# A change to a kernel

A Trainium2 kernel in raw Bass. Each change is traced through the code before it is run; then its result is given, and at the end why.

## The inputs

From the reference program:

~~~python
kernel_name = 'mk_gnn_preln_d2_gnn_r8_1de512'
~~~

The reference program's inputs, by name, type and shape:

~~~text
x: float32 [6250, 64]
src: int32 [200000]
dst: int32 [200000]
edge_type_32: int32 [200000]
edge_weight: float32 [200000]
L0_gnn_weight: float32 [4, 64, 64]
L0_gnn_w_comp: float32 [32, 4]
L0_gnn_bias: float32 [64]
L1_gnn_W1_l: float32 [64, 32]
L1_gnn_b1: float32 [32]
L1_gnn_W1_r: float32 [64, 32]
L1_gnn_W2_l: float32 [32, 64]
L1_gnn_b2: float32 [64]
L1_gnn_W2_r: float32 [32, 64]
~~~

## The kernel

This version passes the check below. Parts that the changes do not touch are left out, as marked.

~~~python
from contextlib import ExitStack
import concourse.bass as bass
from concourse import mybir
def gnn_kernel(nc, x, src, dst, etype, weight_e, w_basis, w_comp, bias,
               w1_l, b1, w1_r, w2_l, b2, w2_r, out):
    f32, bf16, i32, u32 = mybir.dt.float32, mybir.dt.bfloat16, mybir.dt.int32, mybir.dt.uint32
    f16, f8 = mybir.dt.float16, mybir.dt.float8e4
    ALU, ACT, AX = mybir.AluOpType, mybir.ActivationFunctionType, mybir.AxisListType.X
    P = 128
    N, D = x.shape
    E = src.shape[0]
    NB, NR = w_basis.shape[0], w_comp.shape[0]
    HID = w1_l.shape[1]
    EPS = 1e-5
    TPG = 4
    WIN = 24
    U = 8
    SUB = 128
    BLK = -(-E // (P * SUB))
    FULL_T = E // SUB
    REST = E - FULL_T * SUB
    GROUPS = -(-(-(-E // SUB)) // (TPG * U)) * U
    STEPS = GROUPS // U
    GB = P // TPG
    GALL = BLK * GB
    TALL = BLK * P
    NBLK = -(-N // P)
    NREST = N - (NBLK - 1) * P
    ACCW = NBLK * P + WIN
    XMAX = -(-N // WIN)
    XN = N // P
    XREST = N - XN * P
    KEYS_AFTER = 2
    XH = (XN + 2) // 2
    ST = U * TPG
    PAD = 1_000_000
    WD = 8
    WCOL = WD * NBLK
    WVIS = 3
    WPS = 2 * U
    NW = WPS * STEPS
    WP, WC = 112, NW // 112
    HW = WPS // 2
    HDST = HW * WD
    HALVES = 2 * STEPS
    EXACT = 16
    CH = 8
    FULLC = HALVES // CH
    RESTH = HALVES - FULLC * CH
    NBUF = 3
    TRIPS = FULLC // NBUF
    H3W = 3 * HID + 1
    HROW = 112
    assert XN + 1 == NBLK and 0 < XREST < P and NR * TPG == P and D == 64 and WP * WC == NW and NW * WD == NBLK * P
    assert CH * HDST == 512 and TRIPS * NBUF == FULLC and RESTH > 0
    tables = [nc.dram_tensor(f"table{k}", (N, D), f32).ap() for k in range(3)]
    meta_dram = nc.dram_tensor("meta_dram", (2, GALL), i32).ap()
    tiles_dram = nc.dram_tensor("tiles_dram", (2, TALL), f32).ap()
    keys_dram = nc.dram_tensor("keys_dram", (TALL, SUB * 2), f32).ap()
    start_dram = nc.dram_tensor("start_dram", (NW,), i32).ap()
    types_dram = nc.dram_tensor("types_dram", ((STEPS + 2) * ST * SUB,), i32).ap()
    early_dram = nc.dram_tensor("early_dram", (HALVES + 4, HROW, HDST), f32).ap()
    a_dram = nc.dram_tensor("a_dram", (HALVES + 3, P, NBLK * HDST // 2), bf16).ap()
    with ExitStack() as ctx:
        def sb(name, shape, dt):
            return ctx.enter_context(nc.sbuf_tensor(name, shape, dt))
        def sem(name):
            return ctx.enter_context(nc.semaphore(name))
        a_words = CH * NBLK * HDST // 4
        arena_rows = sb("arena_rows", [P, a_words], f32)
        def in_arena(arena, n, dt):
            return arena[:, n * TALL:(n + 1) * TALL].bitcast(dt)
        dst_rows, src_rows, wgt_rows = (in_arena(arena_rows, n, dt).rearrange("p (b e) -> p b e", e=SUB)
                                        for n, dt in enumerate((i32, i32, f32)))
        edge_rows_f = sb("edge_rows_f", [P, 2, BLK, SUB], f32)
        dst_rows_f, src_rows_f = edge_rows_f[:, 0, :, :], edge_rows_f[:, 1, :, :]
        arena_cols = sb("arena_cols", [P, a_words], f32)
        dst_rel, src_cols, wgt_cols = (in_arena(arena_cols, n, f32) for n in range(3))
        arena_coef = sb("arena_coef", [P, (STEPS + 1) * ST * NB], f32)
        low_high = sb("low_high", [P, 3, 16], f32)
        low_high_t = sb("low_high_t", [BLK, 2, GB], f32)
        meta_t = sb("meta_t", [BLK, 2, GB], i32)
        tables_i = sb("tables_i", [33, 2 * GALL], i32)
        meta = tables_i[0:1, :].rearrange("p (k g) -> p k g", k=2)
        starts = tables_i[32:33, 0:NW]
        shift = sb("shift", [P, XMAX], f32)
        types = sb("types", [P, U * SUB], i32)
        types_hot = sb("types_hot", [P, U * SUB], bf16)
        no_type = sb("no_type", [64, ((STEPS + 2) * ST * SUB - E) // 64], i32)
        thr_i = sb("thr_i", [P, WC], i32)
        thr = sb("thr", [P, 3, WC], f32)
        tile_cnt = sb("tile_cnt", [P, WC], f32)
        tile_cnt_i = sb("tile_cnt_i", [P, WC], i32)
        edge_cnt = sb("edge_cnt", [P, WC], f32)
        start_i = sb("start_i", [P, WC], i32)
        arena_win = sb("arena_win", [P, NW + WVIS * (P + WCOL) + WCOL // 2], f32)
        win_used = [0]
        def in_arena_win(n, dt):
            win_used[0] += n
            return arena_win[:, win_used[0] - n:win_used[0]].bitcast(dt)
        wbase = in_arena_win(NW, f32)
        iota_l = sb("iota_l", [P, P], f16)
        iota_q = sb("iota_q", [P, WCOL], f16)
        keys = sb("keys", [P, WPS, WVIS, 2], f32)
        key_rel = sb("key_rel", [P, 2, 2, WVIS], f32)
        row_hot = in_arena_win(WVIS * P, bf16).rearrange("p (j v c) -> p j v c", j=2, v=WVIS)
        col_hot = in_arena_win(WVIS * WCOL, bf16).rearrange("p (j v c) -> p j v c", j=2, v=WVIS)
        above = in_arena_win(WCOL // 2, bf16)
        a_half = edge_rows_f[:, :, :, :].rearrange("p a b e -> p (a b e)")[:, 0:NBLK * HDST // 2].bitcast(f8).rearrange(
            "p (h b d) -> p h b d", h=2, b=NBLK)
        above_sum = sb("above_sum", [P, NW], f32)
        base_bc = above_sum[:, 0:GALL].bitcast(i32)
        neg_exact = sb("neg_exact", [P, 1], f32)
        faults = sb("faults", [P, 8], f32)
        fault_i = sb("fault_i", [1, 1], i32)
        ones = sb("ones", [P, 1], f32)
        from_parts = sb("from_parts", [H3W, HID + 1], f32)
        rel_i = sb("rel_i", [P, 1], i32)
        rel_of_p = sb("rel_of_p", [P, 1], f32)
        comp_f = sb("comp_f", [P, TPG * NB], f32)
        comp_r = sb("comp_r", [P, TPG * NB], f32)
        comp_parts = sb("comp_parts", [P, 3, TPG * NB], bf16)
        ident = sb("ident", [P, P], f32)
        iota_i = sb("iota_i", [P, WIN], i32)
        iota = sb("iota", [P, WIN], f32)
        idx = sb("idx", [P, U, TPG], i32)
        rows = sb("rows", [P, U, TPG, D], f32)
        hot = sb("hot", [P, 2, TPG, WIN], f32)
        wts = sb("wts", [P, 2, TPG, NB, WIN], f32)
        x_rel = sb("x_rel", [P, TPG], f32)
        x_hot = sb("x_hot", [P, TPG, WIN], f32)
        x_wts = sb("x_wts", [P, TPG, NB, WIN], f32)
        acc = sb("acc", [P, 2, ACCW], f32)
        keys_all = arena_coef[:, 0:2 * TALL].rearrange("p (b e k) -> p b e k", e=SUB, k=2)
        scratch = arena_coef[:, 2 * TALL:3 * TALL]
        wbase_i = arena_coef[:, 3 * TALL:3 * TALL + NW].bitcast(i32)
        iota_w_i = arena_coef[:, 3 * TALL + NW:3 * TALL + NW + WCOL].bitcast(i32)
        iota_l_i = arena_coef[:, 3 * TALL + NW + WCOL:3 * TALL + NW + WCOL + P].bitcast(i32)
        tile_high = arena_win[:, NW:NW + TALL]
        shift_i = arena_rows[:, a_words - XMAX:a_words].bitcast(i32)
        rows_flat = rows[:, :, :, :].rearrange("p u t d -> p (u t d)")
        blk_of_i = arena_cols[:, 0:TALL].bitcast(i32)
        tiles_t = rows_flat[0:BLK, 0:2 * P].rearrange("p (k t) -> p k t", k=2)
        key_rows = arena_rows[0:WP, 0:WC * SUB * 2].rearrange("p (c f) -> p c f", f=SUB * 2)
        norm_mid = arena_rows[:, 0:NBLK * D].rearrange("p (j d) -> p j d", d=D)
        xb = arena_rows[:, 0:NBLK * D].rearrange("p (b d) -> p b d", d=D)
        PW = (NBLK * H3W + 1) // 2
        parts1 = arena_rows[:, NBLK * D:NBLK * D + PW].bitcast(bf16)[:, 0:NBLK * H3W].rearrange(
            "p (b c) -> p b c", c=H3W)
        sums_st = acc[:, 1, 0:NBUF * 512].rearrange("p (n c) -> p n c", n=NBUF)
        hid_t = acc[0:HID, 1, NBUF * 512:(NBUF + 1) * 512]
        hid_at = (NBUF + 1) * 512
        hid_c, rest_c = (acc[:, 1, hid_at + n * 4 * HID:hid_at + (n + 1) * 4 * HID].rearrange(
            "p (q c) -> p q c", c=HID) for n in range(2))
        parts_at = hid_at + 8 * HID
        early_ld = acc[:, 1, parts_at + PW:parts_at + PW + NBUF * 512].rearrange("p (n c) -> p n c", n=NBUF)
        parts2 = acc[:, 1, parts_at:parts_at + PW].bitcast(bf16)[:, 0:NBLK * H3W].rearrange(
            "p (b c) -> p b c", c=H3W)
        node_rows_a = sb("node_rows_a", [P, XN + 2, D], f32)
        xa = node_rows_a[:, 0:NBLK, :]
        g_rows = node_rows_a[:, 0:NBLK, :]
        NT = FULL_T + 1
        tile_rows = node_rows_a[0:1, :, :].rearrange("p j d -> p (j d)")[:, 0:2 * NT].rearrange(
            "p (k t) -> p k t", k=2)
        xc = sb("xc", [P, NBLK, D], f32)
        right1 = xc[:, 0:NBLK, 0:HID]
        centred = edge_rows_f[:, :, :, :].rearrange("p a b e -> p (a b e)")[:, 0:NBLK * D].rearrange(
            "p (b d) -> p b d", d=D)
        blk_used = [NBLK * HDST // 2]
        def in_edge_rows(n):
            blk_used[0] += n
            assert blk_used[0] <= 2 * BLK * SUB
            return edge_rows_f[:, :, :, :].rearrange("p a b e -> p (a b e)")[:, blk_used[0] - n:blk_used[0]]
        blk_x = in_edge_rows(2 * D).rearrange("p (j d) -> p j d", j=2)
        blk_sum = in_edge_rows(4 * P).rearrange("p (j h n) -> p j h n", j=2, h=2)
        blk_rows = in_edge_rows(2 * D).rearrange("p (j d) -> p j d", j=2)
        blk_sq = in_edge_rows(D)
        blk_t = in_edge_rows(2 * P)[0:D, :].rearrange("p (j n) -> p j n", j=2)
        blk_g = in_edge_rows(2 * (HID + 1)).rearrange("p (j d) -> p j d", j=2)
        early_st = in_edge_rows(2 * HDST).rearrange("p (h d) -> p h d", h=2)
        blk_stat = sb("blk_stat", [P, 2, 4], f32)
        eps = sb("eps", [P, 1], f32)
        nodes_i = sb("nodes_i", [1, STEPS - 2], i32)
        stat = sb("stat", [P, 4, NBLK], f32)
        recip_cnt = sb("recip_cnt", [P, NBLK], f32)
        basis_sb = sb("basis_sb", [P, 2, D], f32)
        w1_sb = sb("w1_sb", [D, 2 * HID], f32)
        w2l_sb = sb("w2l_sb", [H3W, D], f32)
        w2r_sb = sb("w2r_sb", [HID, D], f32)
        bias_bc = sb("bias_bc", [P, D], f32)
        b1_bc = sb("b1_bc", [P, HID], f32)
        b2_bc = sb("b2_bc", [P, D], f32)
        ps = ctx.enter_context(nc.psum_tensor("ps", [P, 8, 512], f32))
        blk_banks = [(ps[:, 6, :], ps[:, 7, :]), (ps[:, 0, :], ps[:, 1, :])]
        early_ps = ps[0:H3W, 7, 0:HDST]
        coef = ps[:, 2, ST * NB:2 * ST * NB].rearrange("p (t b) -> p t b", b=NB)
        s_pad = sem("s_pad")
        s_dst = sem("s_dst")
        s_src = sem("s_src")
        s_wgt = sem("s_wgt")
        s_xa = sem("s_xa")
        mid_ready = sem("mid_ready")
        squared = sem("squared")
        s_comp = sem("s_comp")
        s_consts = sem("s_consts")
        types_stored = sem("types_stored")
        types_loaded = sem("types_loaded")
        pool_consts = sem("pool_consts")
        dve_step = sem("dve_step")
        from_parts_step = sem("from_parts_step")
        rows_cast = sem("rows_cast")
        keys_ready = sem("keys_ready")
        keys_stored = sem("keys_stored")
        low_high_ready = sem("low_high_ready")
        low_high_tr = sem("low_high_tr")
        tiles_ready = sem("tiles_ready")
        tiles_stored = sem("tiles_stored")
        tile_high_back = sem("tile_high_back")
        tile_rows_back = sem("tile_rows_back")
        meta_ready = sem("meta_ready")
        meta_stored = sem("meta_stored")
        meta_back = sem("meta_back")
        thr_ready = sem("thr_ready")
        tile_signs = sem("tile_signs")
        tile_cnt_ready = sem("tile_cnt_ready")
        key_rows_in = sem("key_rows_in")
        starts_ready = sem("starts_ready")
        starts_stored = sem("starts_stored")
        starts_back = sem("starts_back")
        tr_done = sem("tr_done")
        dst_copied = sem("dst_copied")
        cols_copied = sem("cols_copied")
        comp_ready = sem("comp_ready")
        types_hot_ready = sem("types_hot_ready")
        coef_mm = sem("coef_mm")
        coef_done = sem("coef_done")
        var_ready = sem("var_ready")
        std_ready = sem("std_ready")
        table_rows_ready = sem("table_rows_ready")
        table_stored = sem("table_stored")
        idx_ready = sem("idx_ready")
        idx_ready_sage = sem("idx_ready_sage")
        gathers_begun = sem("gathers_begun")
        gathered = [sem(f"gathered{u}") for u in range(U)]
        onehot_ready = sem("onehot_ready")
        wts_ready = sem("wts_ready")
        mm_done = sem("mm_done")
        psum_free = sem("psum_free")
        stand_in = sem("stand_in")
        x_step = sem("x_step")
        x_wts_ready = sem("x_wts_ready")
        x_mm_done = sem("x_mm_done")
        sums_ready = sem("sums_ready")
# ... lines 254 to 302 left out
        def node_rows(dram, first, last):
            return dram[first * P:last * P, :].rearrange("(b p) d -> p b d", p=P)
# ... lines 305 to 307 left out
        POOL_CONSTS = 18
        def late_from(c):
            return max(4 * c - 2, 0)
        CONST_DMAS = 16 * (NB + 6 + 3)
        @block.sync
        def _(sp):
# ... lines 314 to 327 left out
            sp.wait_ge(pool_consts, POOL_CONSTS)
            sp.dma_start(types_dram[E:(STEPS + 2) * ST * SUB].rearrange("(a b) -> a b", a=64),
                         no_type[:, :]).then_inc(types_stored, 16)
            def load_types(first_tile):
                rows_t = types_dram[bass.ds(first_tile * SUB, ST * SUB)].rearrange(
                    "(a g t e) -> a t g e", a=1, t=TPG, e=SUB)
                for t in range(TPG):
                    sp.dma_start(types[t * NR:(t + 1) * NR, :].rearrange("p (g e) -> p g e", e=SUB),
                                 rows_t[:, t, :, :].to_broadcast([NR, U, SUB])).then_inc(types_loaded, 16)
# ... lines 337 to 358 left out
            sp.wait_ge(types_hot_ready, 1)
            load_types(ST)
            for h in range(2):
                sp.dma_start(a_dram[HALVES + 1 + h, :, :],
# ... lines 363 to 372 left out
            def load_keys(it, s):
                sp.wait_ge(hots_ready, it * WPS + (s + 1))
                first = sp.snap(regs[s], min_val=0, max_val=FULL_T * SUB + SUB)
                sp.dma_start(keys[:, s, :, :],
                             keys_flat[bass.ds(first * 2, P * WVIS * 2)].rearrange("(p v k) -> p v k", v=WVIS, k=2)
                             ).then_inc(keys_loaded[s], 16)
            def store_half(index, h):
                sp.dma_start(a_dram[bass.ds(index, 1), :, :].rearrange("a p n -> p (a n)"),
                             a_half[:, h, :, :].rearrange("p b d -> p (b d)").bitcast(bf16)).then_inc(a_stored[h], 16)
            def store_early(index, h):
                sp.dma_start(early_dram[bass.ds(index, 1), :, :].rearrange("a p n -> p (a n)"),
                             early_st[0:HROW, h, :]).then_inc(early_stored[h], 16)
            with sp.Fori(0, STEPS) as it:
# ... lines 386 to 394 left out
                sp.wait_ge(types_hot_ready, it + 2)
                load_types((it + 2) * ST)
                sp.wait_ge(win_read, it * WPS + (HW + 2))
                store_half(it * 2 + 1, 0)
# ... lines 399 to 408 left out
            def load_matrix(chunk, buf, halves=CH, first=0):
                src_cols_ = slice(first * HDST // 2, NBLK * HDST // 2)
                sp.dma_start(a_buf[buf][:, 0:halves, :].bitcast(bf16)[:, :, src_cols_],
                             a_dram[bass.ds(chunk * CH + 1, halves), :, src_cols_].rearrange("h p n -> p h n")
                             ).then_inc(a_loaded[buf], 16)
# ... lines 414 to 450 left out
        def _(pool):
# ... lines 452 to 460 left out
            pool.iota(wbase_i[:, :], [[WCOL, NW]], base=0, channel_multiplier=0).then_inc(pool_consts, 1)
            pool.iota(iota_l_i[:, :], [[1, P]], base=0, channel_multiplier=0).then_inc(pool_consts, 1)
            pool.iota(iota_w_i[:, :], [[1, NBLK], [NBLK, WD]], base=0, channel_multiplier=0).then_inc(pool_consts, 1)
            pool.memset(ident[:, :], 0.0).then_inc(pool_consts, 1)
# ... lines 465 to 479 left out
            def gather_group(k, ready, it, u):
                pool.wait_ge(ready, it * U + (GROUPS * max(k - 1, 0) + u + 1))
                pool.wait_ge(mm_done, it * U + (GROUPS * k + u + 1))
                pool.sem_inc(gathers_begun, 1)
                for t in range(TPG):
                    pool.indirect_dma_start(
                        rows[:, u, t, :], None, tables[k],
                        bass.IndirectOffsetOnAxis(ap=idx[:, u, t:t + 1].bitcast(u32), axis=0),
                    ).then_inc(gathered[u], 16)
            def gathers(k, ready):
                with pool.Fori(0, STEPS) as it:
                    for u in range(U):
                        gather_group(k, ready, it, u)
# ... lines 493 to 496 left out
            for c in range(WC):
                pool.indirect_dma_start(
                    key_rows[:, c, :], None, keys_dram,
                    bass.IndirectOffsetOnAxis(ap=tile_cnt_i[0:WP, c:c + 1].bitcast(u32), axis=0),
                ).then_inc(key_rows_in, 16)
# ... lines 502 to 514 left out
        def _(act):
# ... lines 516 to 518 left out
            for t in range(TPG):
                act.dma_start(comp_f[t * NR:(t + 1) * NR, t * NB:(t + 1) * NB], w_comp).then_inc(s_comp, 16)
            for b in range(NB):
                act.dma_start(basis_sb[(b // 2) * D:(b // 2 + 1) * D, b % 2, :], w_basis[b, :, :]).then_inc(s_consts, 16)
            act.dma_start(w1_sb[:, 0:HID], w1_l).then_inc(s_consts, 16)
# ... lines 524 to 534 left out
            def copy_cols(n):
                tile = src_cols if n < 4 else wgt_cols
                q, w = (n % 4) * 512, min(512, TALL - (n % 4) * 512)
                act.wait_ge(tr_done, n + 1)
                act.activation(tile[:, q:q + w], ps[:, n % 6, 0:w], ACT.Copy).then_inc(cols_copied, 1)
# ... lines 540 to 542 left out
            def copy_idx(tile0, u, ready):
                act.activation(idx[:, u, :], src_cols[:, bass.ds(tile0, TPG)], ACT.Copy).then_inc(ready, 1)
# ... lines 545 to 569 left out
            def copy_early(n, it, h):
                act.wait_ge(early_mm, n + 2)
                act.wait_ge(early_stored[h], it * 16 + (16 if h else 32))
                act.sem_inc(copies_begun, 1)
                act.activation(early_st[0:H3W, h, :], early_ps, ACT.Copy).then_inc(early_read, 1)
            def blk_deviation(i, j, b):
                st = blk_stat[:, j, :]
                act.wait_ge(blk_x_ready, i + 1)
                act.sem_inc(copies_begun, 1)
                act.activation(blk_sq[:, :], xb[:, b, :].rearrange("p a d -> p (a d)"), ACT.Copy, scale=-1.0 / D,
                               accum_out=st[:, 0:1]).then_inc(blk_act, 1)
                act.wait_ge(blk_act, i * 2 + 1)
                act.sem_inc(copies_begun, 1)
                act.activation(blk_sq[:, :], xb[:, b, :].rearrange("p a d -> p (a d)"), ACT.Square, bias=st[:, 0:1],
                               accum_out=st[:, 1:2]).then_inc(blk_act, 1)
                act.wait_ge(blk_act, i * 2 + 2)
                act.activation(st[:, 2:3], st[:, 1:2], ACT.Sqrt, bias=eps[:, 0:1], scale=1.0 / D).then_inc(blk_std, 1)
            def blk_transposed(i, j):
                act.wait_ge(blk_tr, i + 1)
                act.activation(blk_t[:, j, :], blk_banks[j][1][0:D, 0:P], ACT.Copy).then_inc(blk_t_ready, 1)
# ... lines 590 to 593 left out
            with act.Fori(0, STEPS) as it:
                for u in range(U):
# ... lines 596 to 619 left out
                    act.wait_ge(mm_done, it * U + (U + u + 1))
                    copy_idx((it + 1) * ST + u * TPG, u, idx_ready)
                act.reg_mov(blk, blk_next)
                act.reg_mov(blk_next, it)
# ... lines 624 to 629 left out
            def copy_sums(n, bank, stage, wide):
                act.wait_ge(conv_mm, n)
                act.activation(sums_st[0:H3W, stage, 0:wide], ps[0:H3W, bank, 0:wide], ACT.Copy).then_inc(conv_read, 1)
            def copy_hidden(n, wide):
                act.wait_ge(hid_tr, n)
                act.activation(hid_t[:, 0:wide], ps[0:HID, 5, 0:wide], ACT.Copy).then_inc(hid_t_ready, 1)
# ... lines 636 to 654 left out
            with act.Else():
                act.wait_ge(var_ready, 2)
                act.activation(stat[:, 3, 0:NBLK], stat[:, 2, 0:NBLK], ACT.Sqrt).then_inc(std_ready, 1)
                for k in (1, 2):
# ... lines 659 to 661 left out
                    with act.Fori(0, STEPS) as it:
                        for u in range(U):
                            act.wait_ge(mm_done, it * U + (GROUPS * k + u + 1))
                            copy_idx(it * ST + u * TPG, u, idx_ready_sage)
                act.wait_ge(table_rows_ready, 4)
                act.dma_start(node_rows(out, 0, NBLK - 1), g_rows[:, 0:NBLK - 1, :]).then_inc(s_out, 16)
# ... lines 668 to 671 left out
        def _(dve):
            def chain(step, base=0):
                done = [0]
                def link(ins):
                    done[0] += 1
                    ins.then_inc(step, 1)
                    dve.wait_ge(step, base + done[0])
                return link
# ... lines 680 to 689 left out
            def norm(rows_in, mid, res, p, n, waits, link):
                st = stat[0:p, :, 0:n]
                link(dve.tensor_reduce(st[:, 0, :], rows_in, axis=AX, op=ALU.add))
                link(dve.tensor_scalar(st[:, 0, :], st[:, 0, :], 1.0 / D, None, ALU.mult))
                mean = st[:, 0, :].unsqueeze(2).to_broadcast([p, n, D])
                link(dve.tensor_tensor(mid, rows_in, mean, ALU.subtract))
# ... lines 696 to 711 left out
            link(dve.tensor_reduce(low_high[:, 2, BLK - 1:BLK], fill_off, axis=AX, op=ALU.max))
            dve.nop().then_inc(low_high_ready, 1)
            dve.wait_ge(s_src, 48)
            blk_of = blk_of_i.rearrange("p (b e) -> p b e", e=SUB)
            dve.tensor_copy(src_rows_f, src_rows)
            link(dve.tensor_single_scalar(blk_of, src_rows, 7, ALU.logical_shift_right))
            dve.nop().then_inc(rows_cast, 1)
            dve.wait_ge(pool_consts, POOL_CONSTS)
            link(dve.tensor_copy(thr[:, 0, :], thr_i[:, :]))
            dve.tensor_scalar(thr[:, 1, :], thr[:, 0, :], float(NBLK), None, ALU.mult)
            link(dve.tensor_scalar(thr[:, 2, :], thr[:, 0, :], -0.5, None, ALU.add))
            dve.nop().then_inc(thr_ready, 1)
            dve.wait_ge(s_xa, 32)
            st = stat[:, :, 0:NBLK]
            halves = [slice(0, XH), slice(XH, NBLK)]
            link(dve.tensor_reduce(st[:, 0, :], xa, axis=AX, op=ALU.add))
            link(dve.tensor_scalar(st[:, 0, :], st[:, 0, :], 1.0 / D, None, ALU.mult))
            for js in halves:
                mean = st[:, 0, js].unsqueeze(2).to_broadcast([P, js.stop - js.start, D])
                dve.tensor_tensor(norm_mid[:, js, :], xa[:, js, :], mean, ALU.subtract).then_inc(mid_ready, 1)
            dve.wait_ge(low_high_tr, 1)
            tr = ps[0:BLK, 6, 0:3 * P].rearrange("b (k n) -> b k n", k=3)
            link(dve.tensor_copy(tiles_t[:, :, :], tr[:, 0:2, :]))
            dve.nop().then_inc(tiles_ready, 1)
            dve.scalar_tensor_tensor(out=keys_all[:, :, :, 0], in0=dst_rows_f, scalar=float(NBLK), in1=blk_of,
                                     op0=ALU.mult, op1=ALU.add)
            link(dve.scalar_tensor_tensor(out=keys_all[:, :, :, 1], in0=blk_of, scalar=-float(P), in1=src_rows_f,
                                          op0=ALU.mult, op1=ALU.add))
            dve.nop().then_inc(keys_ready, 1)
            for h, js in enumerate(halves):
                dve.wait_ge(squared, h + 1)
                link(dve.tensor_reduce(st[:, 1, js], xc[:, js, :], axis=AX, op=ALU.add))
            dve.tensor_scalar(st[:, 2, :], st[:, 1, :], 1.0 / D, EPS, ALU.mult, ALU.add).then_inc(var_ready, 1)
            dve.wait_ge(std_ready, 1)
            link(dve.reciprocal(st[:, 1, :], st[:, 3, :]))
            scale = st[:, 1, :].unsqueeze(2).to_broadcast([P, NBLK, D])
            dve.wait_ge(mid_ready, 2)
            link(dve.scalar_tensor_tensor(out=xc[:, 0:NBLK, :], in0=norm_mid, scalar=0.0, in1=scale,
                                          op0=ALU.max, op1=ALU.mult))
            dve.nop().then_inc(table_rows_ready, 1)
            by_group = tr.rearrange("b k (g t) -> b k g t", t=TPG)
            dve.tensor_reduce(low_high_t[:, 0, :], by_group[:, 0, :, :], axis=AX, op=ALU.min)
            link(dve.tensor_reduce(low_high_t[:, 1, :], by_group[:, 2, :, :], axis=AX, op=ALU.max))
            link(dve.tensor_scalar(low_high_t[:, 0, :], low_high_t[:, 0, :], float(N - 1), None, ALU.min))
            link(dve.tensor_tensor(low_high_t[:, 1, :], low_high_t[:, 1, :], low_high_t[:, 0, :], ALU.subtract))
            link(dve.tensor_scalar(low_high_t[:, 1, :], low_high_t[:, 1, :], 0.0, -(WIN - 1) / 2, ALU.max, ALU.add))
            link(dve.tensor_scalar(low_high_t[:, 1, :], low_high_t[:, 1, :], 1.0 / WIN, None, ALU.mult))
            link(dve.tensor_copy(meta_t[:, :, :], low_high_t[:, :, :]))
            dve.nop().then_inc(meta_ready, 1)
            dve.wait_ge(tile_signs, WC)
            link(dve.tensor_scalar(tile_cnt[:, :], tile_cnt[:, :], 0.5, TALL / 2, ALU.mult, ALU.add))
            link(dve.tensor_copy(tile_cnt_i[:, :], tile_cnt[:, :]))
            dve.nop().then_inc(tile_cnt_ready, 1)
            dve.tensor_copy(iota[:, :], iota_i[:, :])
            dve.tensor_copy(shift[:, :], shift_i[:, :])
            dve.tensor_copy(wbase[:, :], wbase_i[:, :])
            dve.tensor_copy(iota_l[:, :], iota_l_i[:, :])
            dve.tensor_copy(iota_q[:, :], iota_w_i[:, :])
            link(dve.tensor_single_scalar(rel_i[:, :], rel_i[:, :], NR - 1, ALU.bitwise_and))
            link(dve.tensor_copy(rel_of_p[:, :], rel_i[:, :]))
            for n in range(4):
                q, w = n * 512, min(512, TALL - n * 512)
                dve.wait_ge(tr_done, n + 9)
                dve.tensor_copy(dst_rel[:, q:q + w], ps[:, (n + 8) % 6, 0:w]).then_inc(dst_copied, 1)
            dve.wait_ge(dst_copied, 4)
            def count_below(into, a, b, bound, tmp):
                link(dve.tensor_tensor(tmp, a, b, ALU.subtract))
                link(dve.tensor_scalar(tmp, tmp, bound, None, ALU.is_lt, ALU.add, accum_out=into))
            tmp = scratch[:, 0:BLK * (SUB - 1)].rearrange("p (b e) -> p b e", b=BLK)
            count_below(faults[:, 0:1], dst_rows_f[:, :, 1:SUB], dst_rows_f[:, :, 0:SUB - 1], 0.0, tmp)
            dve.wait_ge(tile_rows_back, 16)
            count_below(faults[0:1, 2:3], tile_rows[:, 0, 1:NT], tile_rows[:, 1, 0:NT - 1], 0.0, scratch[0:1, 0:NT - 1])
            dve.wait_ge(meta_back, 32)
            groups_of = dst_rel.rearrange("p (g t) -> p g t", t=TPG)
            link(dve.tensor_tensor(groups_of, groups_of,
                                   base_bc[:, :].unsqueeze(2).to_broadcast([P, GALL, TPG]), ALU.subtract))
            dve.wait_ge(pool_consts, POOL_CONSTS)
            count_below(faults[0:1, 5:6], meta[0:1, 0, 2 * U - 1:(STEPS - 1) * U:U], nodes_i[:, :], 0.0,
                        scratch[0:1, 0:STEPS - 2])
            dve.memset(a_half[:, 1, :, :].rearrange("p b d -> p (b d)").bitcast(bf16), 0.0)
            link(dve.memset(blk_x[:, :, :], 0.0))
            dve.nop().then_inc(blk_zeroed, 1)
            dve.memset(blk_g[:, :, HID:HID + 1], 1.0)
            dve.wait_ge(s_comp, 16 * TPG)
            link(dve.tensor_copy(comp_parts[:, 0, :], comp_f[:, :]))
            link(dve.tensor_tensor(comp_r[:, :], comp_f[:, :], comp_parts[:, 0, :], ALU.subtract))
            link(dve.tensor_copy(comp_parts[:, 1, :], comp_r[:, :]))
            link(dve.tensor_tensor(comp_r[:, :], comp_r[:, :], comp_parts[:, 1, :], ALU.subtract))
            link(dve.tensor_copy(comp_parts[:, 2, :], comp_r[:, :]))
            dve.nop().then_inc(comp_ready, 1)
            dve.wait_ge(key_rows_in, 16 * WC)
            for c in range(WC):
                link(dve.tensor_scalar(scratch[0:WP, 0:SUB], key_rows[:, c, 0:2 * SUB:2], thr[0:WP, 1, c:c + 1], None,
                                       ALU.is_lt, ALU.add, accum_out=edge_cnt[0:WP, c:c + 1]))
            link(dve.scalar_tensor_tensor(out=edge_cnt[0:WP, :], in0=tile_cnt[0:WP, :], scalar=float(SUB),
                                          in1=edge_cnt[0:WP, :], op0=ALU.mult, op1=ALU.add))
            link(dve.tensor_copy(start_i[0:WP, :], edge_cnt[0:WP, :]))
            dve.nop().then_inc(starts_ready, 1)
            dve.wait_ge(starts_back, 16)
            lens = scratch[32:33, 0:NW - 1]
            link(dve.tensor_tensor(lens, starts[:, 1:NW], starts[:, 0:NW - 1], ALU.subtract))
            link(dve.tensor_scalar(lens, lens, float(P * WVIS), None, ALU.is_gt, ALU.add, accum_out=faults[32:33, 3:4]))
            link(dve.tensor_scalar(faults[32:33, 4:5], starts[:, NW - 1:NW], float(E - P * WVIS), None, ALU.is_lt))
            dve.wait_ge(keys_stored, 16)
            dve.wait_ge(table_stored, 32)
            dve.wait_ge(parts_ready, 1)
            dve.wait_ge(s_consts, CONST_DMAS)
            def types_to_hot(n_expr):
                dve.wait_ge(types_loaded, n_expr * (16 * TPG))
                dve.tensor_scalar(types_hot[:, :], types[:, :], rel_of_p[:, 0:1], None,
                                  ALU.is_equal).then_inc(types_hot_ready, 1)
            def coefficients(n_expr, tile0):
                dve.wait_ge(coef_mm, n_expr)
                dve.tensor_tensor(coef,
                                  ps[:, 5, 0:ST * NB].rearrange("p (t b) -> p t b", b=NB),
                                  wgt_cols[:, bass.ds(tile0, ST)].unsqueeze(2).to_broadcast([P, ST, NB]),
                                  ALU.mult).then_inc(coef_done, 1)
            dve.wait_ge(cols_copied, 8)
            types_to_hot(1)
            coefficients(1, 0)
            iota_w = iota[:, :].unsqueeze(1).to_broadcast([P, TPG, WIN])
            def weigh(into, hots, cf):
                return dve.tensor_tensor(into, hots.unsqueeze(2).to_broadcast([P, TPG, NB, WIN]),
                                         cf.unsqueeze(3).to_broadcast([P, TPG, NB, WIN]), ALU.mult)
            x_done = dve.alloc_register("dve_x_done")
            x_steps = dve.alloc_register("dve_x_steps")
# ... lines 838 to 842 left out
            def window_keys(it, u):
                for j in range(2):
                    dve.wait_ge(keys_loaded[2 * u + j], it * 16 + 16)
                dve.tensor_tensor(key_rel[:, u % 2, :, :], keys[:, 2 * u:2 * u + 2, :, 0],
                                  wbase[:, bass.ds(it * WPS + 2 * u, 2)].unsqueeze(2).to_broadcast([P, 2, WVIS]),
                                  ALU.subtract).then_inc(key_rel_ready, 1)
            BLK_STEPS = 7
            def blk_sums(i, j, b, added):
                dve.wait_ge(psum_free, added)
                dve.tensor_copy(blk_sum[:, j, :, :], acc[:, :, b]).then_inc(blk_summed, 1)
            def blk_done(i, j, n):
                return n if j else i * BLK_STEPS + n
            def blk_layer(n, i, j, b):
                if n == 0:
                    dve.wait_ge(blk_mm, i + 1)
                    dve.tensor_tensor(blk_rows[:, j, :], blk_banks[j][0][:, 0:D], bias_bc[:, :],
                                      ALU.add).then_inc(blk_step[j], 1)
                else:
                    dve.wait_ge(x_loaded[j], 16 if j else i * 16 + 16)
                    dve.wait_ge(blk_step[j], blk_done(i, j, 1))
                    dve.scalar_tensor_tensor(out=xb[:, b, :].rearrange("p a d -> p (a d)"), in0=blk_rows[:, j, :],
                                             scalar=0.0, in1=blk_x[:, j, :], op0=ALU.max, op1=ALU.add
                                             ).then_inc(blk_x_ready, 1)
            def blk_norm(i, j, b):
                st = blk_stat[:, j, :]
                dve.wait_ge(blk_std, i + 1)
                dve.reciprocal(st[:, 3:4], st[:, 2:3]).then_inc(blk_step[j], 1)
                dve.tensor_scalar(blk_rows[:, j, :], xb[:, b, :].rearrange("p a d -> p (a d)"), st[:, 0:1], 0.0,
                                  ALU.add, ALU.max).then_inc(blk_normed, 1)
            def blk_split(n, i, j, b):
                rstd, g = blk_stat[:, j, 3:4], blk_g[:, j, 0:HID]
                hi_one, mid_, lo = (parts1[:, b, a:z].rearrange("p a c -> p (a c)")
                                    for a, z in ((0, HID + 1), (HID + 1, 2 * HID + 1), (2 * HID + 1, H3W)))
                left, right = (blk_banks[j][0][:, D + q * HID:D + (q + 1) * HID] for q in range(2))
                if n == 0:
                    dve.wait_ge(blk_w1_mm, i + 1)
                    if j == 0:
                        dve.wait_ge(parts_ready, i + 1)
                dve.wait_ge(blk_step[j], blk_done(i, j, 2 + n))
                if n == 0:
                    dve.scalar_tensor_tensor(out=right1[:, b, :].rearrange("p a c -> p (a c)"), in0=right,
                                             scalar=rstd, in1=b1_bc[:, :], op0=ALU.mult, op1=ALU.add)
                    ins = dve.tensor_scalar(g, left, rstd, None, ALU.mult)
                elif n == 1:
                    ins = dve.tensor_copy(hi_one, blk_g[:, j, :])
                elif n == 2:
                    ins = dve.tensor_tensor(g, g, hi_one[:, 0:HID], ALU.subtract)
                elif n == 3:
                    ins = dve.tensor_copy(mid_, g)
                elif n == 4:
                    ins = dve.tensor_tensor(g, g, mid_, ALU.subtract)
                else:
                    ins = dve.tensor_copy(lo, g)
                ins.then_inc(blk_step[j] if n < 5 else parts_ready, 1)
            blk = dve.alloc_register("dve_blk")
            blk_next = dve.alloc_register("dve_blk_next")
            dve.reg_mov(blk, 0)
            dve.reg_mov(blk_next, 0)
            def window_hots(it, u, j):
                b = bass.ds(dve.snap(blk, min_val=0, max_val=NBLK - 2), 1)
                dve.wait_ge(win_mm, it * WPS + (2 * u + j + 1))
                for v in range(WVIS):
                    dve.tensor_scalar(row_hot[:, j, v, :], iota_l[:, :], keys[:, 2 * u + j, v, 1:2], None,
                                      ALU.is_equal)
                    if (j, v) == (0, 0):
                        dve.wait_ge(key_rel_ready, it * U + (u + 1))
                    if (u, j) == (1, 1) and v < 2:
                        blk_layer(v, it, 0, b)
                    if (u, j, v) == (3, 1, 1):
                        blk_norm(it, 0, b)
                    if (u, j) == (6, 1):
                        blk_split(v, it, 0, b)
                    if (u, j) == (7, 0):
                        blk_split(3 + v, it, 0, b)
                    ins = dve.tensor_scalar(col_hot[:, j, v, :], iota_q[:, :], key_rel[:, u % 2, j, v:v + 1], None,
                                            ALU.is_equal)
                ins.then_inc(hots_ready, 1)
            def aggregate(k):
                parts, nb = (P, 2) if k == 0 else (D, 1)
                dve.reg_mov(prev, 0)
                dve.memset(ps[:, 1, 0:2 * WIN], 0.0).then_inc(stand_in, 1)
                dve.wait_ge(stand_in, k + 1)
                if k == 0:
                    dve.sem_inc(psum_free, 1)
                def add_sums(slot, base, i_expr):
                    into = acc[0:parts, 0:nb, bass.ds(base, WIN)]
                    dve.wait_ge(mm_done, i_expr + (GROUPS * k + U))
                    dve.wait_ge(psum_free, i_expr + (GROUPS + 1) * k + 1)
                    dve.tensor_tensor(into, into, ps[0:parts, slot, 0:nb * WIN].rearrange("p (b w) -> p b w", w=WIN),
                                      ALU.add).then_inc(psum_free, 1)
                with dve.Fori(0, STEPS) as it:
                    dve.load(regs[0:U], meta[0:1, 0, bass.ds(it * U, U)])
                    dve.load(regs[U:2 * U], meta[0:1, 1, bass.ds(it * U, U)])
                    for u in range(U):
                        i = it * U + u
                        tile0 = it * (U * TPG) + u * TPG
                        extra = dve.snap(regs[U + u], min_val=0, max_val=XMAX - 1)
                        if k == 0 and u == 0:
                            types_to_hot(it + 2)
                        if k == 0 and u == 0:
                            b = dve.snap(blk, min_val=0, max_val=NBLK - 2)
                            blk_sums(it, 0, bass.ds(b * P, P), i + 1)
                        if k == 0:
                            window_keys(it, u)
                        rel = dst_rel[:, bass.ds(tile0, TPG)]
                        cf = coef[:, u * TPG:(u + 1) * TPG, :]
                        if k == 0 and u == 0:
                            dve.wait_ge(coef_done, it + 1)
                        dve.tensor_tensor(hot[:, u % 2, :, :], iota_w, rel.unsqueeze(2).to_broadcast([P, TPG, WIN]),
                                          ALU.is_equal).then_inc(onehot_ready if k == 0 else wts_ready, 1)
                        with dve.If(extra > 0):
                            dve.reg_mov(x_base, regs[u])
                            with dve.Fori(0, extra) as j:
                                dve.tensor_scalar(x_rel[:, :], rel, shift[:, bass.ds(j, 1)], None,
                                                  ALU.add).then_inc(x_step, 1)
                                dve.wait_ge(x_step, dve.snap(x_steps) + 1)
                                ins = dve.tensor_tensor(x_hot[:, :, :], iota_w,
                                                        x_rel[:, :].unsqueeze(2).to_broadcast([P, TPG, WIN]),
                                                        ALU.is_equal)
# ... lines 962 to 983 left out
                        if k == 0 and u == U - 1:
                            dve.wait_ge(wts_ready, i + 1)
                            coefficients(it + 2, (it + 1) * ST)
                        if k == 0 and u == 0:
                            dve.wait_ge(blk_summed, it + 1)
# ... lines 989 to 1013 left out
            def banks(width, p=P):
                return ps[0:p, 0:-(-NBLK // 8), :].rearrange("p k (b d) -> p (k b) d", d=D)[:, 0:NBLK, 0:width]
            def per_node(v, w):
                return v.unsqueeze(2).to_broadcast([P, NBLK, w])
            def per_feature(v, w):
                return v.unsqueeze(1).to_broadcast([P, NBLK, w])
            def transposed(n, p, into):
                for q in range(-(-NBLK // 4)):
                    w = min(4, NBLK - 4 * q) * P
                    dve.wait_ge(node_mm, n + q + 1)
                    dve.tensor_copy(into[:, q * 512:q * 512 + w], ps[0:p, q % 8, 0:w]).then_inc(ps_read, 1)
            NQ = -(-NBLK // 4)
            xb_v, g_v, xc_v = xb[:, :, :], g_rows, xc[:, 0:NBLK, :]
            def general():
# ... lines 1028 to 1046 left out
                dve.wait_ge(node_mm, 3 + NQ)
                link(dve.tensor_scalar(recip_cnt[:, :].unsqueeze(2), banks(HID + 1)[:, :, HID:HID + 1], 1.0, None,
                                       ALU.max))
                link(dve.reciprocal(recip_cnt[:, :], recip_cnt[:, :]))
                hid = g_v[:, :, 0:HID]
                link(dve.tensor_tensor(hid, banks(HID), per_node(recip_cnt[:, :], HID), ALU.mult))
                link(dve.tensor_tensor(hid, hid, right1, ALU.add))
                link(dve.tensor_scalar(hid, hid, 0.0, None, ALU.max))
                dve.nop().then_inc(table_rows_ready, 1)
                dve.nop().then_inc(node_in, 1)
# ... lines 1057 to 1068 left out
            CHUNK_STEPS = 11
            def hidden(c, blk0, w):
# ... lines 1071 to 1075 left out
                dve.wait_ge(sums_mm, c + 1)
                link(dve.tensor_scalar(rc.unsqueeze(2), sums[:, :, HID:HID + 1], 1.0, None, ALU.max))
                dve.sem_inc(recip_begun, 1)
                link(dve.reciprocal(rc, rc))
                link(dve.tensor_tensor(hid, sums[:, :, 0:HID], rc.unsqueeze(2).to_broadcast([P, w, HID]), ALU.mult))
                link(dve.tensor_tensor(hid, hid, right1[:, bass.ds(blk0, w), :], ALU.add))
                dve.tensor_scalar(hid, hid, 0.0, None, ALU.max).then_inc(hid_ready, 1)
                dve.wait_ge(hid_ready, c + 1)
                link(dve.tensor_copy(hi, hid))
# ... lines 1085 to 1092 left out
            def output(e, blk0, w):
                res = g_rows[:, bass.ds(blk0, w), :]
                dve.wait_ge(out_mm, e + 1)
                dve.tensor_tensor(res, ps[:, 4, 0:w * D].rearrange("p (q c) -> p q c", c=D),
                                  recip_cnt[:, bass.ds(blk0, w)].unsqueeze(2).to_broadcast([P, w, D]),
                                  ALU.mult).then_inc(out_step, 1)
                dve.wait_ge(out_step, e + 1)
                dve.tensor_tensor(res, res, xb[:, bass.ds(blk0, w), :], ALU.add).then_inc(out_ready, 1)
            def dense():
                dve.memset(parts2[:, :, HID:HID + 1], 1.0).then_inc(parts2_ready, 1)
                hidden(0, NBLK - 1, 1)
                with dve.Fori(0, TRIPS) as it:
                    for n in range(NBUF):
                        hidden(it * NBUF + (n + 1), it * (-NBUF * 4) + (FULLC - 1 - n) * 4, 4)
                with dve.Fori(0, TRIPS) as it:
                    for n in range(NBUF):
                        output(it * NBUF + n, it * (NBUF * 4) + n * 4, 4)
                output(FULLC, NBLK - 1, 1)
            aggregate(0)
            dve.wait_ge(faults_mm, 1)
            link(dve.tensor_scalar(faults[0:1, 6:7], ps[0:1, 2, 0:1], 1.0, None, ALU.min))
            link(dve.tensor_copy(fault_i[:, :], faults[0:1, 6:7]))
            dve.nop().then_inc(fault_known, 1)
# ... lines 1116 to 1122 left out
        def _(pe):
# ... lines 1124 to 1143 left out
            def type_rows(n_expr, done_before):
                pe.wait_ge(types_hot_ready, n_expr)
                if done_before is not None:
                    pe.wait_ge(coef_done, done_before)
                for g in range(U):
                    for part in range(3):
                        ins = pe.matmul(ps[:, 5, g * TPG * NB:(g + 1) * TPG * NB],
                                        types_hot[:, g * SUB:(g + 1) * SUB], comp_parts[:, part, :],
                                        start=part == 0, stop=part == 2)
                ins.then_inc(coef_mm, 1)
            def window(it, u, j):
                pe.wait_ge(hots_ready, it * WPS + (WPS + 2 * u + j + 1))
                pe.wait_ge(win_read, it * WPS + (2 * u + j + 1))
                for v in range(WVIS):
                    ins = pe.matmul(ps[:, 3 + j, 0:WCOL], row_hot[:, j, v, :], col_hot[:, j, v, :],
                                    start=v == 0, stop=v == WVIS - 1)
                ins.then_inc(win_mm, 1)
            pe.wait_ge(comp_ready, 1)
            type_rows(1, None)
            x_seen = pe.alloc_register("pe_x_seen")
            pe.reg_mov(x_seen, 0)
            regs = [pe.alloc_register(f"pe_extra{n}") for n in range(U)]
            def products(slot, hots, weights, k, u):
                for t in range(TPG):
                    if k:
                        ins = pe.matmul(ps[0:D, slot, 0:WIN], rows[:, u, t, :], hots[:, t, :],
                                        start=t == 0, stop=t == TPG - 1)
                        continue
                    for half in range(2):
                        ins = pe.matmul(ps[half * D:(half + 1) * D, slot, 0:2 * WIN], rows[:, u, t, :],
                                        weights[:, t, 2 * half:2 * half + 2, :].rearrange("p b w -> p (b w)"),
                                        start=t == 0, stop=t == TPG - 1)
                return ins
            def blk_products(i, j):
                pe.wait_ge(blk_summed, i + 1)
                for h in range(2):
                    ins = pe.matmul(blk_banks[j][0][:, 0:D], blk_sum[:, j, h, :], basis_sb[:, h, :],
                                    start=h == 0, stop=h == 1)
                ins.then_inc(blk_mm, 1)
            def blk_transpose(i, j, read=2 * STEPS + 1):
                if j == 0:
                    pe.wait_ge(early_read, read)
                pe.wait_ge(blk_normed, i + 1)
                pe.sem_inc(pe_waited, 1)
                pe.transpose(blk_banks[j][1][0:D, 0:P], blk_rows[:, j, :], ident[:, :]).then_inc(blk_tr, 1)
            def blk_times_w1(i, j):
                pe.wait_ge(blk_t_ready, i + 1)
                pe.matmul(blk_banks[j][0][:, D:2 * D], blk_t[:, j, :], w1_sb[:, :],
                          start=True, stop=True).then_inc(blk_w1_mm, 1)
            def early_sums(n, h, second):
                if not second:
                    pe.wait_ge(early_read, n + 1)
                    pe.sem_inc(pe_waited, 1)
                for b in range(NBLK // 2, NBLK) if second else range(NBLK // 2):
                    ins = pe.matmul(early_ps, parts1[:, b, :], a_half[:, h, b, :],
                                    start=b == 0, stop=b == NBLK - 1)
                if second:
                    ins.then_inc(early_mm, 1)
# ... lines 1202 to 1240 left out
            def from_sums(wide, rhs):
                for b in range(NBLK):
                    for h in range(len(rhs)):
                        k_rows = rhs[h].shape[0]
                        ins = pe.matmul(ps[:, b // 8, (b % 8) * D:(b % 8) * D + wide],
                                        acc[0:k_rows, h, b * P:(b + 1) * P], rhs[h],
                                        start=h == 0, stop=h == len(rhs) - 1)
                ins.then_inc(node_mm, 1)
            def transposes(tile, wide, read_before):
                for b in range(NBLK):
                    if b % 4 == 0 and b // 4 >= 8:
                        pe.wait_ge(ps_read, read_before + b // 4 - 7)
                    ins = pe.transpose(ps[0:wide, b // 4 % 8, (b % 4) * P:(b % 4 + 1) * P], tile[:, b, 0:wide],
                                       ident[:, :])
                    if b % 4 == 3 or b == NBLK - 1:
                        ins.then_inc(node_mm, 1)
            def from_transposed(p, rhs):
                for b in range(NBLK):
                    ins = pe.matmul(ps[:, b // 8, (b % 8) * D:(b % 8 + 1) * D], acc[0:p, 1, b * P:(b + 1) * P], rhs,
                                    start=True, stop=True)
                ins.then_inc(node_mm, 1)
            def dense_begins(n):
                pe.wait_ge(conv_read, n)
                pe.sem_inc(pe_waited, 1)
            def dense(buf, bank, blocks, lo, hi, parts):
                for q in range(lo, hi):
                    b, halves = blocks[q]
                    ins = pe.matmul(ps[0:H3W, bank, 0:halves * HDST], parts[:, b, :],
                                    a_buf[buf][:, 0:halves, b * HDST:(b + 1) * HDST],
                                    start=q == 0, stop=q == len(blocks) - 1)
                if hi == len(blocks):
                    ins.then_inc(conv_mm, 1)
            def times(done, stage, w, weights, wide, early=None):
                for q in range(w):
                    cols = slice(q * P, (q + 1) * P)
                    ins = pe.matmul(ps[:, 4, q * D:q * D + wide], sums_st[0:H3W, stage, cols], weights,
                                    start=True, stop=early is None)
                    if early is not None:
                        ins = pe.matmul(ps[:, 4, q * D:q * D + wide], early_ld[0:H3W, early, cols], weights,
                                        start=False, stop=True)
                ins.then_inc(done, 1)
            def sums_hidden(e):
                pe.wait_ge(conv_read, e + (NBUF + 1))
                early = e % NBUF if 0 < e < FULLC else None
                if early is not None:
                    pe.wait_ge(early_loaded[early], 16 * ((e - 1) // NBUF + 1))
                times(sums_mm, (e - 1) % NBUF if e else 0, 4 if e else 1, from_parts[:, :], HID + 1, early)
            def transpose_hidden(e):
                pe.wait_ge(hid_ready, e + 1)
                for q in range(4 if e else 1):
                    ins = pe.transpose(ps[0:HID, 5, q * P:(q + 1) * P], hid_c[:, q, :], ident[:, :])
                ins.then_inc(hid_tr, 1)
            def times_w2r(e):
                pe.wait_ge(hid_t_ready, e + 1)
                for q in range(4 if e else 1):
                    ins = pe.matmul(ps[:, 6, q * D:(q + 1) * D], hid_t[:, q * P:(q + 1) * P], w2r_sb[:, :],
                                    start=True, stop=True)
                ins.then_inc(root_mm, 1)
            def sums_out(f, stage, w):
                pe.wait_ge(conv_read, f + (NBUF + FULLC + 2))
                if not (isinstance(f, int) and f == 0):
                    pe.wait_ge(out_ready, f)
                times(out_mm, stage, w, w2l_sb[:, :], D)
# ... lines 1304 to 1361 left out
            NQ = -(-NBLK // 4)
# ... lines 1363 to 1395 left out
_INS = ['x', 'src', 'dst', 'edge_type_32', 'edge_weight', 'L0_gnn_weight', 'L0_gnn_w_comp', 'L0_gnn_bias',
        'L1_gnn_W1_l', 'L1_gnn_b1', 'L1_gnn_W1_r', 'L1_gnn_W2_l', 'L1_gnn_b2', 'L1_gnn_W2_r']
def kernel(**inputs):
# ... lines 1399 to 1404 left out
    for name in _INS:
        a = _np.ascontiguousarray(inputs[name])
        arrays[f"in_{name}"] = a
        args.append(nc.dram_tensor(f"in_{name}", a.shape, _mybir.dt.from_np(a.dtype), kind="ExternalInput").ap())
    args.append(nc.dram_tensor("out_0", tuple(inputs['x'].shape), _mybir.dt.float32, kind="ExternalOutput").ap())
# ... lines 1410 to 1413 left out
~~~

## The check

Each version is built for the chip and then run in the instruction-level simulator with its race detector on. The run must end, and the outputs must be finite and agree with the reference within bounds. A version can fail by a data race, a semaphore race, a deadlock, NaN or inf, wrong values, a read of memory that it has not written, or a refusal by the build. The simulator fills memory that was never written with NaN and refuses most reads of bytes that still belong to an earlier tile. The race detector takes semaphore waits and drains, with what follows from them, as order. Queue order serves between TensorE's matmuls and transposes, except in the row-tile case below; on another engine it does not order a compute instruction's write after an earlier compute instruction's read, whatever the distance. It also counts as data races, when nothing orders them, two engines on one PSUM bank and 32-partition quadrant, reads included; two matmuls from different row tiles of one tiling mode into one bank and quadrant; and two Pool instructions in which different Q7 cores both read or both write the same 16 partitions, the cores being counted from each operand's start partition. A wait on an engine's compute instruction covers its earlier compute instructions. Most reads of SBUF or PSUM bytes last written under another tensor's name are refused, padding included.

## Change 1, to the kernel above

~~~diff
--- before.py
+++ after.py
@@ -99,7 +99,6 @@
             win_used[0] += n
             return arena_win[:, win_used[0] - n:win_used[0]].bitcast(dt)
         wbase = in_arena_win(NW, f32)
-        iota_l = sb("iota_l", [P, P], f16)
         iota_q = sb("iota_q", [P, WCOL], f16)
         keys = sb("keys", [P, WPS, WVIS, 2], f32)
         key_rel = sb("key_rel", [P, 2, 2, WVIS], f32)
@@ -194,6 +193,7 @@
         blk_banks = [(ps[:, 6, :], ps[:, 7, :]), (ps[:, 0, :], ps[:, 1, :])]
         early_ps = ps[0:H3W, 7, 0:HDST]
         coef = ps[:, 2, ST * NB:2 * ST * NB].rearrange("p (t b) -> p t b", b=NB)
+        iota_l = ps[:, 2, 2 * ST * NB:2 * ST * NB + P]
         s_pad = sem("s_pad")
         s_dst = sem("s_dst")
         s_src = sem("s_src")
~~~

### Trace

1. The diff has two hunks.
 - Hunk 1 removes the SBUF tensor `iota_l`, [P, P] f16.
 - Hunk 2 defines `iota_l` as `ps[:, 2, 2 * ST * NB:2 * ST * NB + P]`, an f32 view in PSUM bank 2. The writer `dve.tensor_copy(iota_l[:, :], iota_l_i[:, :])` and the reader in `window_hots` keep their text. No semaphore changes.

2. Sizes. ST = U*TPG = 32. `weights[:, t, 2 * half:2 * half + 2, :]` with two halves gives NB = 4. So ST*NB = 128, `coef` occupies columns 128..255 of bank 2, and `iota_l` occupies 256..383. These are 128 f32 values on all 128 partitions, inside the 512-column bank. The two views are disjoint, and there is no out-of-bounds access.

3. Is the operand legal? VectorE writes f32, a 4-byte dtype, from an int32 SBUF source; the Trainium skill's PSUM page allows 4-byte writes by VectorE. `row_hot` is then produced by `tensor_scalar` with one PSUM tensor input and an SBUF pointer scalar `keys[..., 1:2]`, output bf16 in SBUF. One tensor input from PSUM is allowed. Values 0..127 are exact in f32. No refusal follows from this.

4. Who else uses bank 2 before the loop? The column transposes go through rotating banks. ACT's `copy_cols(n)` does `act.wait_ge(tr_done, n + 1)` and reads `ps[:, n % 6, 0:w]`. For n = 2 that is bank 2, columns 0..511. The vector side reads `ps[:, (n + 8) % 6, 0:w]` after `dve.wait_ge(tr_done, n + 9)`. For n = 0 that is bank 8 % 6 = 2 with w = min(512, TALL) = 512, since four chunks of 512 are needed for TALL. So transpose batches 2 and 8 both write all of bank 2, columns 256..383 included.

5. Where does the `iota_l` write fall? The vector order is: `wait_ge(tile_signs, WC)`, the `tile_cnt` links, the copies of iota, shift, wbase and then `iota_l`, `iota_q`, `rel_i`, and only then the loop with `tr_done` >= 9. The write therefore precedes the wait for batch 8.

6. Could an earlier wait order batch 8 before the write? From `low_high_tr` on, the waits on other engines are for `low_high_tr` (a transpose into bank 6), `squared`, `std_ready` and `tile_signs`. If ACT makes the signs after all its `copy_cols`, n = 7 waits only `tr_done` >= 8, which covers batches 0..7. Batch 8 is the ninth increment. Nothing printed before the write reaches nine. If ACT makes the signs before `copy_cols(2)`, its read of bank 2 and batch 2 are unordered with the write too. The PE lines that issue the batches are left out.

7. Could the other direction be ordered, batch 8 waiting on the write? The `iota_l` copy carries no increment. The next increments after it are the two `link`s, on `rel_i` and `rel_of_p`, and then `dst_copied`. Batch 8 reuses the bank of batch 2, whose reader is ACT, so its natural gate is `cols_copied`; nothing printed ties it to the vector write.

8. Does either order give right data? If the write lands first, batch 8 overwrites columns 256..383 with transposed destination numbers, and `row_hot` compares against these. If batch 8 lands first, the `iota_l` write replaces those columns, and the later `dve.tensor_copy(dst_rel[:, q:q + w], ps[:, 2, 0:512])` takes 0..127 as the destinations of tiles 256..383. Both lose data. The old SBUF tensor had no such sharer.

9. Bank sharing. The PSUM page of the Trainium skill counts TensorE writing and VectorE accessing one bank and quadrant together as a collision, even at disjoint columns. Here the bytes overlap outright, so batch 8 against the `iota_l` write is both a byte race and a bank conflict.

10. Remaining places. In the loop `coef` already lives in bank 2, so vector reads there are not new in kind, but `window_hots` adds reads at other times. The slots of the extra products and of `faults_mm` (bank 2, column 0) are only partly printed, so this stays open and is not needed. A matmul with `start` clears bits, not data, so it would not erase `iota_l`.

11. Weighing. The deciding fact is that bank 2 is transposed into as batch 8 while the vector engine writes `iota_l` there, before its wait for `tr_done` >= 9. Wrong values would follow in either order, but the missing order itself should be reported first. Forecast: a data race on PSUM bank 2 between the `iota_l` copy and a transpose batch, with wrong values as the alternative should a left-out wait happen to order them.

Verdict before the run: it fails with a data race (chance of passing: 2 in 100).

### Result

The version failed with a data race.

~~~text
PsumBankConflict: PSUM bank conflict (core 0): DVE WRITE(ps) and the earlier PE WRITE(ps) both use PSUM bank 2, partitions 0-31, and nothing orders them: the earlier instruction is PE instruction #33 and engine DVE is only synchronized with PE instructions through #29.
Prior Instruction I-4777 :  PE Matmult out=[dt.float32@ps_set+1408:[[4096, 128], [1, 128]]] in=[dt.float32@ident_set:[[128, 128], [1, 128]], dt.float32@edge_rows_f_set+384:[[3328, 128], [1, 128]]] start_tensor_calc=True stop_tensor_calc=True is_transpose=True tile_size=(128, 128) tile_position=(0, 0)  update:S[tr_done]++1
Current Instruction I-1967 : DVE TensorCopy out=[dt.float32@ps_set+1280:[[4096, 128], [1, 128]]] in=[dt.int32@arena_coef_set+6168:[[6400, 128], [1, 128]]] 
~~~

## Trying a fix

Steps 5 to 9 found it: DVE's I-1967 writes `ps_set+1280` (bank 2, column 256) unordered with PE #33, batch 8's transpose at +1408; DVE has reached only #29. The copy must move past every transpose; the first `coefficients` already writes bank 2 safely there.

~~~diff
--- before.py
+++ after.py
@@ -766,5 +766,4 @@
             dve.tensor_copy(shift[:, :], shift_i[:, :])
             dve.tensor_copy(wbase[:, :], wbase_i[:, :])
-            dve.tensor_copy(iota_l[:, :], iota_l_i[:, :])
             dve.tensor_copy(iota_q[:, :], iota_w_i[:, :])
             link(dve.tensor_single_scalar(rel_i[:, :], rel_i[:, :], NR - 1, ALU.bitwise_and))
@@ -829,4 +828,6 @@
             dve.wait_ge(cols_copied, 8)
             types_to_hot(1)
+            dve.wait_ge(coef_mm, 1)
+            dve.tensor_copy(iota_l[:, :], iota_l_i[:, :])
             coefficients(1, 0)
             iota_w = iota[:, :].unsqueeze(1).to_broadcast([P, TPG, WIN])
~~~

After `coef_mm` reaches 1 the transposes are complete and the batch 8 columns are already in `dst_rel`. The loop's wait on `coef_done` also covers the copy before `window_hots` reads it. `iota_l_i` should still be intact in `arena_coef`. The remaining risk is a left-out matmul into bank 2, such as the extra products or the fault sum, beside the new reads; `coef` likely forces the same order already. Chance of passing: 77 in 100.

The patched version passed the check.

The run confirms that the late copy closes the conflict and that `iota_l` can stay in bank 2; it was not run on a chip. "The copy must move past every transpose" is too strong: only batch 8's write and read of bank 2 matter, and the `dst_copied` wait covers both. The added wait on `coef_mm` is not needed for this, and `coefficients(1, 0)` makes the same wait next, so it holds back only the copy itself. Where `window_hots` is called is a guess at left-out lines.

## Why change 1 failed

The deciding rule is the checker's: two engines on one PSUM bank and quadrant need an order, even at disjoint columns, as in the pair named. The PSUM page states it for the chip too: two such accesses at the same time raise `PSUM_COLLISION`, and a colliding vector write is mostly dropped. Before the change, its separate SBUF tensor kept this copy out of the bank.

The trace in hindsight. Steps 4 and 5 decided it, and both hold. The byte overlap of steps 8 and 9 is real for batch 8's third transpose; the pair that the message names is disjoint, columns 256..383 against 384..511, so the bank rule alone decides that pair.

Step 6 rested on left-out ACT and PE lines. Synchronization through #29 fits its branch with `tr_done` >= 8: 13 + 13 transposes of the first eight batches, and likely three for `low_high`. It does not fit the branch in which batch 2 is unordered too. Step 7 also rested on left-out PE lines, and the message confirms that nothing orders the pair. Step 10 left other bank 2 users open; the patched version keeps the placement and passes in the simulator.

To carry over. When a constant moves from SBUF into a PSUM bank, expand every rotating bank index such as `ps[:, (n + 8) % 6, 0:w]` and check that the constant's write and its reads are ordered, either way round, against every access of another engine to the same bank and quadrant, whatever its columns. Where the bytes overlap, each rotating write and its read must also come both before the constant's write or both after the constant's last read.
